# A change to a kernel

A Trainium2 kernel in Tile for eight cores. Each change is traced through the code before it is run; then its result is given, and at the end why.

## The inputs

From the reference program:

~~~python
kernel_name = 'mk_conv_attn_hybrid_d2_conv_nchw512_r4_289ad9'
~~~

The reference program's inputs, by name, type and shape, before any split over the cores:

~~~text
x: bfloat16 [16, 128, 16, 16]
L0_conv_Wq: bfloat16 [16, 128]
L0_conv_bq: bfloat16 [16]
L0_conv_Wk: bfloat16 [16, 128]
L0_conv_bk: bfloat16 [16]
L0_conv_Wv: bfloat16 [128, 128]
L0_conv_bv: bfloat16 [128]
L0_conv_gamma: bfloat16 [1]
L1_attn_Wq: bfloat16 [128, 128]
L1_attn_Wk: bfloat16 [128, 128]
L1_attn_Wv: bfloat16 [128, 128]
L1_attn_Wo: bfloat16 [128, 128]
L1_ffn_router_w: bfloat16 [128, 8]
L1_ffn_router_b: bfloat16 [8]
L1_ffn_w1: bfloat16 [8, 128, 256]
L1_ffn_b1: bfloat16 [8, 256]
L1_ffn_wg: bfloat16 [8, 256, 256]
L1_ffn_bg: bfloat16 [8, 256]
L1_ffn_wv: bfloat16 [8, 256, 256]
L1_ffn_bv: bfloat16 [8, 256]
L1_ffn_w2: bfloat16 [8, 256, 128]
L1_ffn_b2: bfloat16 [8, 128]
~~~

## The kernel

This version passes the check below.

~~~python
import contextlib
import ml_dtypes
import numpy as np
from concourse.libnrt import PhysicalAddress, get_dma_mask_from_physical, logical_to_physical_core_id
from concourse import mybir
ORDER = """
pQ00:0 st1 rp:1 pK00:2 pK01:3 v0:4 K00@A pQ01:5 Q00@V ln1 kr00_3@G kr00_2@V kr00_1@V Q01@A ns S2:0 kr00_0@G
sc1 V0@A S1:1 K01@A S0:5 M1 S3:4 kr01_0@G fl1:3 F0:2 F1:2 kr01_1@G aT1@A M0 S4:2 kr01_2@G v1:3 pQ11:1 M3
kr01_3@G V1@A q200:5 Q11@A S6:3 M2 q2c00@A pK11:4 pQ10:1 E1:5 K11@A M6 q201:0 Q10@A S7:4 kr11_0@G X1 M4 E0:1
kr11_2@G S12:3 q2c01@A kr11_1@G M7 pK10:5 X0 S5:2 kr11_3@G E3:0 K10@A M5 E2:1 X3 PV0:4 kr10_3@G S13:5 M12
PV1:4 X2 kr10_0@G q210:2 PV3:4 kr10_1@G M13 S11:0 q2c10@A S8:1 kr10_2@G E6:2 M11 z PV2:4 E7:5 X6 S9:3 M8 E5:0
X7 PV6:4 S10:2 M9 X5 E4:1 PV7:4 M10 S15:5 X4 wc PV5:4 q230:0 M15 S14:3 q2c30@A PV4:4 q220:2 nrm0 E13:0 q2c20@A
E12:5 X13 M14 E11:2 nfl0:4 X12 E10:1 ot0@V E9:0 X11 add0 q231:5 xr0@V X9 PV12:4 E8:3 q2c31@V PV13:4 X10 raw0
fst0 PV9:4 E14:5 X8 PV10:4 E15:1 xf0@V pow0 PV11:4 PV8:4 dot0 X15 sca@V F2:3 X14 PV15:4 score0 F3:3 ms0 F4:3
xfl0:3 PV14:4 F5:5 xT0@A F6:5 nrm1 F7:5 exs0 GQ0:3 tl GQ2:5 G0 GQ7:4 GQ1:1 nfl1:0 g0:2 dg01 ot1@V SI0 gx0 add1
gt0:0 SI7 GQ3:3 dg03 gtc0@V VQ0:2 xr1@V SI1 VQ1:4 AC0 g1:0 SI2 dg02 GQ4:1 gx1@A fst1 W0 T0 SI3 g3:2 AC1 VQ2:0
pow1 hi1@A g2:5 gx3@A GQ6:3 lo1@V GQ5:4 gx2@A AC2 scb@G hl1:2 W1 SI6 xf1@V VQ6:5 SI5 VQ5:0 AC6 dot1 VQ4:3 vc5
VQ7:4 ms1 score1 SI4 xfl1:5 W6 AC5 W2 xT1@A AC4 VQ3:1 tanh GQ8:5 vc3 GQ15:0 G1 GQ12:3 SI8 GQ13:2 AC3 W5 SI15
GQ14:5 W4 SI13 AC7 GQ11:0 dg11 SI14 g4:1 W3 gx4 SI12 W7 GQ9:5 dg13 SI11 yo0 g5:4 VQ9:1 SI9 gx5@V GQ10:3 dg12
VQ8:0 SI10 AC9 g7:5 VQ10:4 gx7@A gt1:2 AC8 VQ11:3 g6:1 vc11 VQ14:5 gtc1@V AC10 VQ15:0 gx6@A W8 AC11 W9 AC15
vc14 T1 VQ12:1 VQ13:4 AC14 AC12 W11 W15 AC13 W10 W12 W14 W13 yo1
"""
AXES = ("core_a", "core_b", "hbm")
F32 = mybir.dt.float32
F16 = mybir.dt.float16
BF16 = mybir.dt.bfloat16
ACT = mybir.ActivationFunctionType
ALU = mybir.AluOpType
AX = mybir.AxisListType
def input_shard_spec():
    s = {"x": (AXES, None, None, None)}
    for n in ("w1", "wg", "wv"):
        s["L1_ffn_" + n] = (AXES, None, None)
    for n in ("b1", "bg", "bv"):
        s["L1_ffn_" + n] = (AXES, None)
    return s
def _constants():
    eye = np.eye(128, dtype=np.float32)
    idx = np.arange(128)
    blk = (idx[:, None] // 4 == idx[None, :] // 4).astype(np.float32) * 0.25
    small = np.zeros((128, 4), np.float32)
    small[:, 1] = 1e-5
    small[:, 2] = (idx % 32 == 16).astype(np.float32)
    small[:, 3] = -0.5
    c32 = np.concatenate([blk, small], axis=1)
    dT = eye.copy()
    dT[127, :] = -1.0
    dT[:, 127] = 0.0
    e127 = np.zeros((128, 128), np.float32)
    e127[0, 127] = 1.0
    cbf = np.concatenate([eye, dT, e127], axis=1).astype(ml_dtypes.bfloat16)
    return c32, cbf, eye.astype(np.float16), eye
def kernel(tc, ins, outs):
    nc = tc.nc
    out = outs[0]
    groups = [list(range(8))]
    c32d, cbfd, cfhd, cidd = (nc.inline_tensor(a, name=n) for a, n in zip(_constants(), ("c32d", "cbfd", "cfhd", "cidd")))
    ET = mybir.EngineType
    with (
        tc.manual_schedule(engines={ET.PE, ET.DVE, ET.Activation, ET.Pool}),
        tc.sbuf_pool(name="const", bufs=1) as cp,
        tc.sbuf_pool(name="work", bufs=1) as wp,
        tc.sbuf_pool(name="rot", bufs=3) as rp,
        tc.psum_pool(name="pr", bufs=2) as prp,
        tc.psum_pool(name="b0", bufs=1) as bp0,
        tc.psum_pool(name="b1", bufs=1) as bp1,
        tc.psum_pool(name="b2", bufs=1) as bp2,
        tc.psum_pool(name="b3", bufs=1) as bp3,
        tc.psum_pool(name="b4", bufs=1) as bp4,
        tc.psum_pool(name="b5", bufs=1) as bp5,
    ):
        def bank(pool, name):
            return lambda shape, dt=F32: pool.tile(shape, dt, name=name, tag=name)
        pr = bank(prp, "pr")
        banks = [bank(p, f"b{i}") for i, p in enumerate((bp0, bp1, bp2, bp3, bp4, bp5))]
        pl, pm = banks[0], banks[1]
        def pair(i):
            n = [0]
            def f(shape, dt=F32):
                n[0] += 1
                return banks[i + n[0] % 2](shape, dt)
            return f
        pe, ps = pair(2), pair(4)
        mm = nc.tensor.matmul
        x = cp.tile([128, 2, 256], BF16, name="x")
        c32 = cp.tile([128, 132], F32, name="c32")
        idf_ = cp.tile([128, 128], F32, name="idf")
        cbf = cp.tile([128, 3, 128], BF16, name="cbf")
        idh = cp.tile([128, 128], F16, name="idh")
        l0w = cp.tile([128, 2, 128], BF16, name="l0w")
        l0T = cp.tile([128, 2, 4, 32], BF16, name="l0T")
        lkT = cp.tile([128, 16], BF16, name="lkT")
        cols = cp.tile([128, 2], BF16, name="cols")
        bkb = cp.tile([128, 16], BF16, name="bkb")
        bvb = cp.tile([128, 128], BF16, name="bvb")
        brow = cp.tile([128, 768], BF16, name="brow")
        rbb = cp.tile([128, 8], BF16, name="rbb")
        aw = cp.tile([128, 4, 128], BF16, name="aw")
        w1 = cp.tile([128, 256], BF16, name="w1")
        wgv = cp.tile([128, 2, 2, 256], BF16, name="wgv")
        rw = cp.tile([128, 8], BF16, name="rw")
        b2 = cp.tile([128, 128], BF16, name="b2")
        w2 = cp.tile([128, 8, 2, 128], BF16, name="w2")
        B1, BG = 0, 256
        blk, idf = c32[:, 0:128], idf_[:]
        zeps, eps, kone, mhalf = c32[:, 128:130], c32[:, 129:130], c32[:, 130:131], c32[:, 131:132]
        idb, dT, e127 = cbf[:, 0], cbf[:, 1], cbf[:, 2]
        V_, A_, G_, T_ = nc.vector, nc.scalar, nc.gpsimd, nc.tensor
        kT = wp.tile([128, 4, 4, 32], F16, name="kT")
        wqk = cp.tile([128, 2, 8, 32], BF16, name="wqk")
        wvo = cp.tile([128, 2, 128], BF16, name="wvo")
        Kms = [wp.tile([128, 2, 4, 256], F16, name=f"Km{b}") for b in range(2)]
        V = wp.tile([128, 4, 8, 17], F16, name="V")
        nms = [[wp.tile([128, 2, 4, 32], F16, name=f"nm{b}{g}") for g in range(2)] for b in range(2)]
        gts = [wp.tile([128, 256], F16, name=f"gt{b}") for b in range(2)]
        colf = cp.tile([128, 2], F32, name="colf")
        rwf = wp.tile([128, 8], F32, name="rwf")
        ones = wp.tile([128, 128], BF16, name="ones")
        wz = wp.tile([128, 256], BF16, name="wz")
        def warm(n, tile=None):
            t = pl([128, 256]) if tile is None else tile
            for _ in range(n):
                mm(t[:, 0:256], wz[:, 0:128], wz[:], start=True, stop=True)
        A_.preload_act_table_set("natural_log_exp_and_others")
        nc.sync.dma_start(out=x[:], in_=ins["x"].rearrange("b c h w -> c b (h w)"))
        A_.dma_start(out=c32[:], in_=c32d[:, :])
        V_.memset(l0w[:, 1], 0.0)
        V_.memset(wz[:], 0.0)
        V_.memset(l0T[:, 1], 0.0)
        V_.memset(brow[:], 0.0)
        V_.memset(Kms[0][:], 0.0)
        G_.dma_start(out=l0w[32:48, 1, :], in_=ins["L0_conv_Wq"][:, :])
        G_.dma_start(out=l0w[0:16, 1, :], in_=ins["L0_conv_Wk"][:, :])
        nc.sync.dma_start(out=cbf[:], in_=cbfd[:, :].rearrange("p (a c) -> p a c", a=3))
        A_.dma_start(out=l0w[:, 0, :], in_=ins["L0_conv_Wv"][:, :])
        nc.sync.dma_start(out=idh[:], in_=cfhd[:, :])
        G_.memset(cols[:], 0.0)
        G_.dma_start(out=bkb[:], in_=ins["L0_conv_bk"][:].unsqueeze(0).to_broadcast([128, 16]))
        G_.dma_start(out=bvb[:], in_=ins["L0_conv_bv"][:].unsqueeze(0).to_broadcast([128, 128]))
        for r in (0, 32, 64):
            G_.dma_start(out=cols[r:r + 16, 0:1], in_=ins["L0_conv_bq"][:].unsqueeze(1))
        G_.dma_start(out=cols[:, 1:2], in_=ins["L0_conv_gamma"][:].unsqueeze(0).to_broadcast([128, 1]))
        for i, n in enumerate(("Wq", "Wk", "Wv", "Wo")):
            nc.sync.dma_start(out=aw[:, i, :], in_=ins["L1_attn_" + n][:, :])
        nc.sync.dma_start(out=w1[:], in_=ins["L1_ffn_w1"].rearrange("e c h -> c (e h)"))
        nc.sync.dma_start(out=brow[0:1, B1:B1 + 256], in_=ins["L1_ffn_b1"][:, :])
        nc.sync.dma_start(out=wgv[:, :, 0], in_=ins["L1_ffn_wg"].rearrange("e (k p) f -> p (e k) f", p=128))
        nc.sync.dma_start(out=wgv[:, :, 1], in_=ins["L1_ffn_wv"].rearrange("e (k p) f -> p (e k) f", p=128))
        nc.sync.dma_start(out=brow[0:1, BG:BG + 256], in_=ins["L1_ffn_bg"][:, :])
        nc.sync.dma_start(out=brow[0:1, BG + 256:BG + 512], in_=ins["L1_ffn_bv"][:, :])
        nc.sync.dma_start(out=rw[:], in_=ins["L1_ffn_router_w"][:, :])
        nc.sync.dma_start(out=rbb[:], in_=ins["L1_ffn_router_b"][:].unsqueeze(0).to_broadcast([128, 8]))
        nc.sync.dma_start(out=idf_[:], in_=cidd[:, :])
        nc.sync.dma_start(out=w2[:], in_=ins["L1_ffn_w2"].rearrange("e (k p) d -> p e k d", p=128))
        Rs = [pr([128, 4, 128]) for _ in range(2)]
        xt = x[:].rearrange("p b (t n) -> p (b t) n", n=128)
        xn = wp.tile([128, 2, 256], F16, name="xn")
        xlo = wp.tile([128, 2, 256], F16, name="xlo")
        x32 = wp.tile([128, 2, 256], F32, name="x32")
        xnt = xn[:].rearrange("p b (t n) -> p (b t) n", n=128)
        xlot = xlo[:].rearrange("p b (t n) -> p (b t) n", n=128)
        sts = [wp.tile([128, 6], F32, name=f"st{b}") for b in range(2)]
        mvs = [wp.tile([128, 2], F32, name=f"mv{b}") for b in range(2)]
        gss = [wp.tile([128, 3], F32, name=f"gs{b}") for b in range(2)]
        grss = [wp.tile([128, 1], F32, name=f"grs{b}") for b in range(2)]
        warm(12)
        for b in range(2):
            V_.bn_stats(sts[b][:], x[:, b])
        for b in range(2):
            V_.bn_aggr(mvs[b][:], sts[b][:])
        for b in range(2):
            V_.scalar_tensor_tensor(mvs[b][:, 1:2], mvs[b][:, 0:1], mvs[b][:, 0:1], mvs[b][:, 1:2], op0=ALU.mult, op1=ALU.add)
        for t in range(4):
            mm(Rs[t // 2][:, t % 2], xt[:, t], idb, start=(t % 2 == 0), stop=False, skip_group_check=True)
        warm_t = pl([128, 256])
        warm(1, warm_t)
        l0p = pe([128, 2, 128], BF16)
        gps = [pm([128, 2]), ps([128, 2])]
        mm(gps[0][:], blk, mvs[0][:], start=True, stop=True)
        for i in (1, 0):
            T_.transpose(l0p[:, i], l0w[:, i], idb)
        mm(gps[1][:], blk, mvs[1][:], start=True, stop=True)
        warm(4, warm_t)
        V_.memset(kT[:], 0.0)
        V_.memset(wqk[:], 0.0)
        lnvs = [wp.tile([128, 1], F32, name=f"glnv{b}") for b in range(2)]
        def gn_stats(b):
            V_.tensor_tensor(gss[b][:, 0:2], gps[b][:], zeps, op=ALU.add)
            V_.scalar_tensor_tensor(gss[b][:, 2:3], gss[b][:, 0:1], gss[b][:, 0:1], gss[b][:, 1:2], op0=ALU.mult, op1=ALU.subtract)
            A_.activation(lnvs[b][:], gss[b][:, 2:3], ACT.Ln, scale=-1.0)
            A_.activation(grss[b][:], lnvs[b][:], ACT.Exp, scale=-0.5)
        def gn_apply(eng, dst, b):
            eng.tensor_scalar(dst, x[:, b], gss[b][:, 0:1], grss[b][:, 0:1], op0=ALU.subtract, op1=ALU.mult)
        gn_stats(0)
        V_.tensor_copy(lkT[:], l0p[:, 1, 0:16])
        V_.tensor_copy(l0T[:, 1, 0:3, 0:16], l0p[:, 1, 32:48].unsqueeze(1).to_broadcast([128, 3, 16]))
        A_.copy(l0T[:, 0].rearrange("p r d -> p (r d)"), l0p[:, 0])
        gn_stats(1)
        gn_apply(V_, xn[:, 0], 0)
        gn_apply(V_, xn[:, 1], 1)
        gn_apply(G_, x32[:, 0], 0)
        G_.tensor_tensor(xlo[:, 0], x32[:, 0], xn[:, 0], op=ALU.subtract)
        G_.memset(V[:], 1.0)
        for g in range(2):
            G_.memset(nms[0][g][:], 0.0)
        G_.memset(ones[:], 1.0)
        G_.tensor_copy(rwf[:], rw[:])
        G_.memset(b2[:], 0.0)
        for g in range(2):
            G_.memset(nms[1][g][:], 0.0)
        for b in range(2):
            G_.memset(gts[b][:], 0.0)
        G_.memset(Kms[1][:], 0.0)
        nc.sync.dma_start(out=b2[0:8, :], in_=ins["L1_ffn_b2"][:, :])
        vT = wp.tile([128, 4, 128], F16, name="vT")
        q = wp.tile([128, 4, 128], F16, name="q")
        vkT = wp.tile([128, 2, 128], F16, name="vkT")
        qb = [q[:, 2 * b:2 * b + 2].rearrange("p a b -> p (a b)") for b in range(2)]
        tt = [range(2 * b, 2 * b + 2) for b in range(2)]
        kps, vps, qps, vkps = [], [], [], []
        def l0_kv(b):
            kp = pm([128, 2, 16])
            vp = ps([128, 2, 128])
            for t in tt[b]:
                mm(kp[:, t - 2 * b], xnt[:, t], lkT[:], start=True, stop=True)
            for t in tt[b]:
                mm(vp[:, t - 2 * b], xnt[:, t], l0T[:, 0].rearrange("p r d -> p (r d)"), start=True, stop=True)
            V_.tensor_tensor(
                kT[:, 2 * b:2 * b + 2, 0:3, 0:16],
                kp[:].unsqueeze(2).to_broadcast([128, 2, 3, 16]),
                bkb[:].unsqueeze(1).unsqueeze(1).to_broadcast([128, 2, 3, 16]), op=ALU.add)
            A_.copy(vT[:, 2 * b:2 * b + 2], vp[:])
        def l0_q(b):
            qp = pe([128, 256])
            mm(qp[:], l0T[:, 1].rearrange("p r d -> p (r d)"), xn[:, b], start=True, stop=True)
            A_.activation(qb[b], qp[:], ACT.Identity, bias=colf[:, 0:1])
            qps.append(qp)
        def l0_qlo(b):
            V_.scalar_tensor_tensor(qb[b][32:64], qps[b][32:64], colf[32:64, 0:1], qb[b][32:64], op0=ALU.add, op1=ALU.subtract)
        def l0_vk(b):
            vkp = ps([128, 128])
            for t in tt[b]:
                mm(vkp[:], kT[:, t].rearrange("p r d -> p (r d)"), bvb[:], start=(t == 2 * b), stop=False)
            for t in tt[b]:
                mm(vkp[:], kT[:, t].rearrange("p r d -> p (r d)"), vT[:, t], start=False, stop=(t == 2 * b + 1))
            vkps.append(vkp)
        def l0_vkT(b):
            V_.tensor_scalar(vkT[:, b], vkps[b][:], colf[:, 1:2], None, op0=ALU.mult)
            V_.scalar_tensor_tensor(vkT[64:96, b], vkps[b][64:96], colf[64:96, 1:2], vkT[64:96, b], op0=ALU.mult, op1=ALU.subtract)
        def l0_add(b, src, last=False):
            for t in tt[b]:
                mm(Rs[b][:, t % 2], src[:, t], vkT[:, b] if last else idh[:], start=False, stop=last, skip_group_check=True)
        l0_kv(0)
        A_.copy(colf[:], cols[:])
        l0_q(0)
        l0_kv(1)
        l0_vk(0)
        l0_vkT(0)
        l0_q(1)
        l0_add(0, xnt)
        l0_add(0, xlot)
        l0_qlo(0)
        l0_add(1, xnt)
        gn_apply(V_, x32[:, 1], 1)
        mp = pl([128, 2, 128])
        w1m = wp.tile([128, 2, 128], F16, name="w1m")
        wown = wp.tile([128, 512], BF16, name="wown")
        wall = wp.tile([128, 8, 512], BF16, name="wall")
        for k in range(2):
            mm(mp[:, k], brow[:, B1 + 128 * k:B1 + 128 * k + 128], e127, start=(k == 0), stop=False, skip_group_check=True)
            mm(mp[:, k], w1[:, 128 * k:128 * k + 128], dT, start=False, stop=(k == 1), skip_group_check=True)
        A_.copy(w1m[:], mp[:])
        awp = pm([128, 4, 128], BF16)
        for i in range(4):
            T_.transpose(awp[:, i], aw[:, i], idb)
        awv = awp[:].rearrange("p i (h d) -> p i h d", d=16)
        A_.mul(wqk[:, 0, :, 0:16], awv[:, 0], 0.25)
        A_.copy(wqk[:, 1, :, 0:16], awv[:, 1])
        A_.copy(wvo[:], awp[:, 2:4])
        l0_add(0, q, True)
        l0_vk(1)
        def stats(src, name):
            mvt = wp.tile([128, 2, 2], F32, name=f"{name}mv")
            bss = [wp.tile([128, 6], F32, name=f"{name}bs{i}") for i in range(2)]
            for i in range(2):
                V_.bn_stats(bss[i][:], src[:, i])
            for i in range(2):
                V_.bn_aggr(mvt[:, i], bss[i][:])
            return mvt
        def rstd(mvt, name, pw=False):
            rs = wp.tile([128, 2], F32, name=f"{name}rs")
            t = wp.tile([128, 2], F32, name=f"{name}ve")
            if pw:
                V_.tensor_scalar(t[:], mvt[:, :, 1], 1e-5, None, op0=ALU.add)
                G_.tensor_tensor(rs[:], t[:], mhalf.to_broadcast([128, 2]), op=ALU.pow)
            else:
                A_.activation(t[:], mvt[:, :, 1], ACT.Ln, bias=eps)
                A_.activation(rs[:], t[:], ACT.Exp, scale=-0.5)
            return rs
        def scale(src, mvt, rs, name):
            xl = wp.tile([128, 2, 128], F16, name=f"{name}xl")
            for i in range(2):
                V_.tensor_scalar(xl[:, i], src[:, i], mvt[:, i, 0:1], rs[:, i:i + 1], op0=ALU.subtract, op1=ALU.mult)
            return xl
        def flip(xl, pool, eng, name):
            tp = pool([128, 2, 128], F16)
            for i in range(2):
                T_.transpose(tp[:, i], xl[:, i], idh[:])
            a = wp.tile([128, 256], F16, name=name)
            (eng.copy if eng is A_ else eng.tensor_copy)(a[:], tp[:].rearrange("p t n -> p (t n)"))
            return a
        m0 = stats(Rs[0], "a0")
        r0 = rstd(m0, "a0")
        V_.tensor_tensor(xlo[:, 1], x32[:, 1], xn[:, 1], op=ALU.subtract)
        l0_qlo(1)
        fp = pl([128, 512])
        mm(fp[:], e127, brow[:, BG:BG + 512], start=True, stop=False)
        for k in range(2):
            mm(fp[:], w1m[:, k], wgv[:, k].rearrange("p a f -> p (a f)"), start=False, stop=(k == 1))
        A_.copy(wown[:], fp[:])
        with tc.collective(replica_groups=groups, shared_outs=[wall[:]], sems=1) as cc:
            (recv,) = cc.sems
            inc = cc.remote_dma_broadcast_einops(wall[:], wown[:], remote_sem=recv, repeat="R p f -> S p R f")
            cc.wait_inc(recv, inc, acquire=[wall[:]])
        l0_add(1, xlot)
        aa = []
        xl0 = scale(Rs[0], m0, r0, "a0")
        l0_vkT(1)
        aa.append(flip(xl0, pm, A_, "at0"))
        l0_add(1, q, True)
        POOL_PRODUCTS, Q2_PARTS, SPLIT = (3, 5, 11, 14), [[(0, 1), (2, 3)], [(0, 1, 2, 3)], [(0, 1, 2, 3)], [(0, 1), (2, 3)]], (0, 1)
        ENG = {"A": A_, "V": V_, "G": G_}
        on = [None]
        def copy(dst, src):
            eng = ENG[on[0] or "A"]
            (eng.copy if eng is A_ else eng.tensor_copy)(dst, src)
        def sb(shape, dt, name):
            return [wp.tile(shape, dt, name=f"{name}{b}") for b in range(2)]
        Qs, Ks = sb([128, 2, 256], F16, "Q"), sb([128, 2, 256], F16, "K")
        xrs, xfs = sb([128, 2, 128], F32, "xr"), sb([128, 2, 128], F32, "xf")
        xhs = sb([128, 2, 128], F16, "xh")
        scs, tops, exs, msks, ds = (sb([128, 2, 8], F32, n) for n in ("sc", "top", "ex", "msk", "d"))
        zs, Gs = sb([128, 2, 1], F32, "z"), sb([128, 2, 8], F16, "G")
        ves, rss = sb([128, 2], F32, "fve"), sb([128, 2], F32, "frs")
        dgs = sb([128, 4, 2, 2, 128], F16, "dg")
        xTs, ons, ots, yos = sb([128, 256], F16, "fT"), sb([128, 2, 8, 16], F16, "on"), sb([128, 2, 128], F16, "ot"), sb([128, 256], BF16, "yo")
        rls = sb([128, 2, 8, 1], F32, "rl")
        th, om = (wp.tile([128, 2, 8], F32, name=n) for n in ("th", "om"))
        rwc = wp.tile([128, 8], F32, name="rwc")
        rwp = wp.tile([128, 2, 8], F16, name="rwp")
        hls = sb([128, 2, 2, 128], F16, "hl")
        hlT = sb([128, 2, 2, 128], F16, "hlT")
        every = wp.tile([128, 8, 256], BF16, name="every")
        last = [wp.tile([128, 3 + h, 256], BF16, name=f"last{h}") for h in range(2)]
        ov = out.rearrange("(r b) c h w -> b c r (h w)", b=2)
        aa.append(wp.tile([128, 256], F16, name="at1"))
        P = {}
        fills, alloc = {}, list(banks)
        def taking(k):
            def f(*a):
                fills.pop(k, None)
                return alloc[k](*a)
            return f
        for k in range(6):
            banks[k] = taking(k)
        units = [(b, g, j) for b in range(2) for g in range(2) for j in range(4)]
        q2of, ln1, mts, ys, pts, xgs, sgs, acs, vcs, left = {}, {}, {}, {}, {}, {}, {}, {}, {}, {}
        def flat(t):
            return t.rearrange("p h d -> p (h d)")
        def project(n, k, w):
            b, g = int(n[2]), int(n[3])
            P[n] = banks[k]([128, 256])
            mm(P[n][:], flat(wqk[:, w, 4 * g:4 * g + 4]), aa[b][:], start=True, stop=True)
        def s_pK(n, k):
            project(n, k, 1)
        def s_pQ(n, k):
            project(n, k, 0)
        def s_K(n, k):
            b, g = int(n[1]), int(n[2])
            if on[0] == "V":
                V_.tensor_scalar(Ks[b][:, g], P["p" + n][:], kone, None, op0=ALU.add)
            else:
                A_.activation(Ks[b][:, g], P["p" + n][:], ACT.Identity, bias=kone)
        def s_Q(n, k):
            b, g = int(n[1]), int(n[2])
            copy(Qs[b][:, g], P["p" + n][:])
        def s_kr(n, k):
            b, g, j = int(n[2]), int(n[3]), int(n[5])
            ENG[on[0]].tensor_copy(Kms[b][32 * j:32 * j + 32, g, j], Ks[b][32 * j:32 * j + 32, g])
        def s_v(n, k):
            b = int(n[1])
            P[n] = banks[k]([128, 2, 8, 16])
            for i in range(2):
                mm(flat(P[n][:, i]), aa[b][:, 128 * i:128 * i + 128], wvo[:, 0], start=True, stop=True)
        def s_V(n, k):
            b = int(n[1])
            copy(V[:, 2 * b:2 * b + 2, :, 0:16].rearrange("p t h d -> p (t h) d"), P[f"v{b}"][:].rearrange("p t h d -> p (t h) d"))
        def s_rp(n, k):
            P[n] = banks[k]([128, 8])
            mm(P[n][:], ones[:], rw[:], start=True, stop=True)
        def s_ns(n, k):
            V_.scalar_tensor_tensor(rwc[:], P["rp"][:], -1.0 / 128, rwf[:], op0=ALU.mult, op1=ALU.add)
        def s_wc(n, k):
            G_.tensor_copy(rwp[:, 0], rwc[:])
            G_.tensor_tensor(rwp[:, 1], rwc[:], rwp[:, 0], op=ALU.subtract)
        def s_st(n, k):
            ln1["m"] = stats(Rs[1], "a1")
        def s_ln(n, k):
            ln1["r"] = rstd(ln1["m"], "a1")
        def s_sc(n, k):
            if n == "sc1":
                ln1["x"] = scale(Rs[1], ln1["m"], ln1["r"], "a1")
                return
            b = "ab".index(n[2])
            for i in range(2):
                ENG[on[0]].tensor_scalar(xhs[b][:, i], xrs[b][:, i], mts[b][:, i, 0:1], rss[b][:, i:i + 1], op0=ALU.subtract, op1=ALU.mult)
        def transposes(n, k, srcs, rows=128):
            P[n] = banks[k]([128, 2, 128], F16)
            for i in range(2):
                T_.transpose(P[n][0:rows, i], srcs[i], idh[:])
        def s_fl(n, k):
            transposes(n, k, [ln1["x"][:, i] for i in range(2)])
        def s_aT(n, k):
            copy(aa[1][:], flat(P["fl1"][:]))
        def s_q2(n, k):
            gi = int(n[2])
            b, g = divmod(gi, 2)
            P[n] = banks[k]([128, 256])
            mm(P[n][:], flat(wqk[:, 0, 4 * g:4 * g + 4]), aa[b][:], start=True, stop=False, skip_group_check=True)
            for qt in range(2):
                mm(P[n][:, 128 * qt:128 * qt + 128], flat(nms[b][g][:, qt]), idh[:], start=False, stop=(qt == 1), skip_group_check=True)
        def s_q2c(n, k):
            gi, part = int(n[3]), int(n[4])
            t = wp.tile([128, 256], F16, name="q2t" + n[3:])
            copy(t[:], P["q2" + n[3:]][:])
            for j in Q2_PARTS[gi][part]:
                q2of[4 * gi + j] = t
        def s_S(n, k):
            b, g, j = units[int(n[1:])]
            P[n] = banks[k]([128, 2, 256])
            for qt in range(2):
                mm(P[n][:, qt], Qs[b][:, g, 128 * qt:128 * qt + 128], Kms[b][:, g, j], start=True, stop=True)
        def s_M(n, k):
            b, g, j = units[int(n[1:])]
            V_.tensor_reduce(nms[b][g][:, :, j, 16], P["S" + n[1:]][:], axis=AX.X, op=ALU.max, negate=True)
        def s_E(n, k):
            u = int(n[1:])
            b, g, j = units[u]
            P[n] = banks[k]([128, 2, 256])
            for kt in range(2):
                mm(P[n][:, kt], Kms[b][:, g, j, 128 * kt:128 * kt + 128], q2of[u][:], start=True, stop=True)
        def s_X(n, k):
            u = int(n[1:])
            pts[u] = wp.tile([128, 2, 256], F16, name=f"pt{u}")
            A_.activation(pts[u][:], P[f"E{u}"][:], ACT.Exp)
        def s_PV(n, k):
            u = int(n[2:])
            b, g, j = units[u]
            h = 4 * g + j
            if f"ops{b}" not in P:
                P[f"ops{b}"] = banks[k]([128, 2, 8, 17])
            for qt in range(2):
                for kt in range(2):
                    mm(P[f"ops{b}"][:, qt, h], pts[u][:, kt, 128 * qt:128 * qt + 128], V[:, 2 * b + kt, h], start=(kt == 0), stop=(kt == 1))
        def s_nrm(n, k):
            b = int(n[3])
            o = P[f"ops{b}"]
            V_.reciprocal(rls[b][:], o[:, :, :, 16:17])
            V_.tensor_tensor(ons[b][:], o[:, :, :, 0:16], rls[b][:].to_broadcast([128, 2, 8, 16]), op=ALU.mult)
        def s_nfl(n, k):
            transposes(n, k, [flat(ons[int(n[3])][:, i]) for i in range(2)])
        def s_ot(n, k):
            b = int(n[2])
            copy(ots[b][:], P[f"nfl{b}"][:])
        def s_add(n, k):
            b = int(n[3])
            for qt in range(2):
                mm(Rs[b][:, qt], ots[b][:, qt], wvo[:, 1], start=False, stop=True, skip_group_check=True)
        def s_xr(n, k):
            b = int(n[2])
            copy(xrs[b][:], Rs[b][:, 0:2])
        def s_hi(n, k):
            b = int(n[2])
            copy(hls[b][:, 0], xrs[b][:])
        def s_lo(n, k):
            b = int(n[2])
            ENG[on[0]].tensor_tensor(hls[b][:, 1], xrs[b][:], hls[b][:, 0], op=ALU.subtract)
        def s_hl(n, k):
            b = int(n[2])
            P[n] = banks[k]([128, 2, 2, 128], F16)
            for h in range(2):
                for i in range(2):
                    T_.transpose(P[n][:, h, i], hls[b][:, h, i], idh[:])
        def s_raw(n, k):
            b = int(n[3])
            for i in range(2):
                T_.transpose(Rs[b][:, 2 + i], xrs[b][:, i], idf)
        def s_fst(n, k):
            b = int(n[3])
            mts[b] = stats(xrs[b], f"f{b}")
            if b == 1:
                V_.tensor_scalar(ves[b][:], mts[b][:, :, 1], 1e-5, None, op0=ALU.add)
        def s_pow(n, k):
            b = int(n[3])
            if b == 0:
                A_.activation(ves[b][:], mts[b][:, :, 1], ACT.Ln, bias=eps)
                A_.activation(rss[b][:], ves[b][:], ACT.Exp, scale=-0.5)
            else:
                G_.tensor_tensor(rss[b][:], ves[b][:], mhalf.to_broadcast([128, 2]), op=ALU.pow)
        def s_xf(n, k):
            b = int(n[2])
            if SPLIT[b]:
                copy(hlT[b][:], P[f"hl{b}"][:])
            else:
                copy(xfs[b][:], Rs[b][:, 2:4])
        def s_dot(n, k):
            b = int(n[3])
            for i in range(2):
                o = Rs[b][:, 0, 8 * i:8 * i + 8]
                if SPLIT[b]:
                    for j, (h, w) in enumerate(((0, 0), (1, 0), (0, 1))):
                        mm(o, hlT[b][:, h, i], rwp[:, w], start=(j == 0), stop=(j == 2), skip_group_check=True)
                else:
                    mm(o, xfs[b][:, i], rwc[:], start=True, stop=True)
        def s_ms(n, k):
            G_.memset(xhs[int(n[2])][:, :, 127:128], 1.0)
        def s_score(n, k):
            b = int(n[5])
            for i in range(2):
                V_.scalar_tensor_tensor(scs[b][:, i], Rs[b][:, 0, 8 * i:8 * i + 8], rss[b][:, i:i + 1], rbb[:], op0=ALU.mult, op1=ALU.add)
            for i in range(2):
                V_.max(tops[b][:, i], scs[b][:, i])
            V_.tensor_tensor(ds[b][:], scs[b][:], tops[b][:, :, 0:1].to_broadcast([128, 2, 8]), op=ALU.subtract)
            V_.tensor_tensor(msks[b][:], scs[b][:], tops[b][:, :, 1:2].to_broadcast([128, 2, 8]), op=ALU.is_ge)
        def s_exs(n, k):
            A_.activation(exs[0][:], ds[0][:], ACT.Exp)
        def s_tanh(n, k):
            A_.activation(th[:], ds[1][:], ACT.Tanh, scale=0.5)
        def s_G(n, k):
            b = int(n[1])
            if b == 1:
                V_.tensor_scalar(om[:], th[:], -1.0, 1.0, op0=ALU.mult, op1=ALU.add)
                V_.reciprocal(om[:], om[:])
                V_.scalar_tensor_tensor(exs[1][:], th[:], 1.0, om[:], op0=ALU.add, op1=ALU.mult)
            V_.reduce_sum(zs[b][:], exs[b][:], axis=AX.X)
            V_.reciprocal(zs[b][:], zs[b][:])
            for i in range(2):
                V_.scalar_tensor_tensor(Gs[b][:, i], exs[b][:, i], zs[b][:, i], msks[b][:, i], op0=ALU.mult, op1=ALU.mult)
        def s_dg(n, k):
            b, e2 = int(n[2]), int(n[3])
            G_.tensor_tensor(
                dgs[b][:, e2],
                idh[:].unsqueeze(1).unsqueeze(1).to_broadcast([128, 2, 2, 128]),
                Gs[b][:, :, 2 * e2:2 * e2 + 2].unsqueeze(3).to_broadcast([128, 2, 2, 128]),
                op=ALU.mult,
            )
        def s_xfl(n, k):
            transposes(n, k, [xhs[int(n[3])][:, i] for i in range(2)])
        def s_xT(n, k):
            b = int(n[2])
            copy(xTs[b][:], flat(P[f"xfl{b}"][:]))
        def s_gt(n, k):
            transposes(n, k, [Gs[int(n[2])][:, i] for i in range(2)], 8)
        def s_gtc(n, k):
            b = int(n[3])
            copy(gts[b][0:8, :], flat(P[f"gt{b}"][0:8]))
        def s_g(n, k):
            p = int(n[1])
            b, e2 = divmod(p, 4)
            gb = P[n] = banks[k]([128, 2, 2, 128])
            for t in range(2):
                if e2 == 0:
                    for i in range(2):
                        mm(gb[:, t, i], Gs[b][:, t, i:i + 1].to_broadcast([128, 128]), idh[:], start=True, stop=True)
                else:
                    mm(flat(gb[:, t]), xhs[b][:, t], flat(dgs[b][:, e2, t]), start=True, stop=True)
        def s_gx(n, k):
            p = int(n[2])
            b, e2 = divmod(p, 4)
            xgs[p] = wp.tile([128, 2, 2, 128], F16, name=f"xg{p}")
            xgv = xgs[p][:].rearrange("p e t n -> p t e n")
            if e2 == 0:
                V_.tensor_tensor(xgv, P[f"g{p}"][:], xTs[b][:].rearrange("p (t n) -> p t n", t=2).unsqueeze(2).to_broadcast([128, 2, 2, 128]), op=ALU.mult)
            else:
                copy(xgv, P[f"g{p}"][:])
        def s_GQ(n, k):
            b, i = divmod(int(n[2:]), 8)
            P[n] = banks[k]([128, 2, 256])
            for f in range(2):
                mm(P[n][:, f], wall[:, i, 128 * f:128 * f + 128], xTs[b][:], start=True, stop=True)
        def s_SI(n, k):
            e = int(n[2:])
            sgs[e] = wp.tile([128, 2, 256], BF16, name=f"sg{e}")
            A_.activation(sgs[e][:], P[f"GQ{e}"][:], ACT.Silu)
        def s_VQ(n, k):
            e = int(n[2:])
            P[n] = banks[k]([128, 2, 256])
            for f in range(2):
                mm(P[n][:, f], wall[:, e % 8, 256 + 128 * f:384 + 128 * f], xgs[e // 2][:, e % 2].rearrange("p t n -> p (t n)"), start=True, stop=True)
        def s_vc(n, k):
            e = int(n[2:])
            vcs[e] = wp.tile([128, 2, 256], BF16, name=f"vc{e}")
            A_.copy(vcs[e][:], P[f"VQ{e}"][:])
        def s_AC(n, k):
            e = int(n[2:])
            acs[e] = wp.tile([128, 2, 256], BF16, name=f"ac{e}")
            if e in POOL_PRODUCTS:
                G_.tensor_tensor(acs[e][:], vcs[e][:], sgs[e][:], op=ALU.mult)
            else:
                V_.tensor_tensor(acs[e][:], P[f"VQ{e}"][:], sgs[e][:], op=ALU.mult)
        def s_W(n, k):
            e = int(n[1:])
            b, i = divmod(e, 8)
            if b not in ys:
                ys[b], left[b] = pr([128, 256]), 9
            left[b] -= 1
            for f in range(2):
                mm(ys[b][:], w2[:, i, f], acs[e][:, f], start=(left[b] == 8 and f == 0), stop=(left[b] == 0 and f == 1), skip_group_check=True)
        def s_T(n, k):
            b = int(n[1])
            left[b] -= 1
            mm(ys[b][:], b2[:], gts[b][:], start=False, stop=(left[b] == 0), skip_group_check=True)
        def s_F(n, k):
            if k not in fills:
                fills[k] = alloc[k]([128, 256])
            warm(1, fills[k])
        steps = {n[2:]: f for n, f in locals().items() if n.startswith("s_")}
        with contextlib.ExitStack() as stack:
            def s_z(n, k):
                for h in range(2):
                    G_.memset(last[h][:], 0.0)
            def s_tl(n, k):
                A_.preload_act_table_set("silu_and_others")
                P["cc"] = stack.enter_context(tc.collective(replica_groups=groups, shared_outs=[every[:], last[0][:], last[1][:]], sems=3))
            def s_yo(n, k):
                b, cc = int(n[2]), P["cc"]
                res = hlT[b][:, 0].rearrange("p t n -> p (t n)") if SPLIT[b] else flat(xfs[b])
                V_.tensor_tensor(yos[b][:], ys[b][:], res, op=ALU.add)
                if b == 1:
                    for arm in tc.SwitchCoreId([ET.Pool], n=128):
                        r = arm.logical % 8
                        phys = [logical_to_physical_core_id(arm.logical - r + i, arm.node_id_4) for i in range(8)]
                        masks = [get_dma_mask_from_physical(p, phys[0]) for p in phys]
                        root = PhysicalAddress.from_phys(phys[0], node_id=arm.node_id_4)
                        if r > 0:
                            cc.remote_dma(last[r // 4][:, r - (1, 4)[r // 4]], yos[1][:], remote_sem=cc.sems[1 + r // 4], pid=root.pnc, routing_id=arm.pa.rid, dma_engine_mask=masks[r])
                        else:
                            for h in range(2):
                                cc.wait_inc(cc.sems[1 + h], sum(m.bit_count() for m in masks[(1, 4)[h]:4 * h + 4]), acquire=[last[h][:]])
                    A_.dma_start(out=ov[1, :, 0], in_=yos[1][:])
                    for h in range(2):
                        nc.sync.dma_start(out=ov[1, :, (1, 4)[h]:4 * h + 4], in_=last[h][:])
                    return
                inc = cc.remote_dma_broadcast_einops(every[:], yos[0][:], remote_sem=cc.sems[0], repeat="R p f -> S p R f")
                cc.wait_inc(cc.sems[0], inc, acquire=[every[:]])
                nc.sync.dma_start(out=ov[0], in_=every[:])
            steps["yo"], steps["tl"], steps["z"] = s_yo, s_tl, s_z
            for tok in ORDER.split():
                tok, _, eng = tok.partition("@")
                n, _, k = tok.partition(":")
                on[0] = eng or None
                stem = max((s for s in steps if n.startswith(s) and n[len(s):][:1] in ("", *"0123456789ab")), key=len)
                steps[stem](n, int(k) if k else None)
~~~

## The check

Each version is built for the chip and then run in the instruction-level simulator with its race detector on. The run must end, and the outputs must be finite and agree with the reference within bounds. A version can fail by a data race, a semaphore race, a deadlock, NaN or inf, wrong values, a read of memory that it has not written, or a refusal by the build. The simulator fills memory that was never written with NaN and refuses most reads of bytes that still belong to an earlier tile. Tile gives a tile its slot at its first write; tiles of one tag take their slots in the order in which the code first writes them, while other ready work may be reordered; a deadlock over slots is found when the kernel is built. The race detector takes semaphore waits and drains, with what follows from them, as order. Queue order serves between TensorE's matmuls and transposes, except in the row-tile case below; on another engine it does not order a compute instruction's write after an earlier compute instruction's read, whatever the distance. It also counts as data races, when nothing orders them, two engines on one PSUM bank and 32-partition quadrant, reads included; two matmuls from different row tiles of one tiling mode into one bank and quadrant; and two Pool instructions in which different Q7 cores both read or both write the same 16 partitions, the cores being counted from each operand's start partition. A wait on an engine's compute instruction covers its earlier compute instructions. Most reads of SBUF or PSUM bytes last written under another tensor's name are refused, padding included.

## Change 1, to the kernel above

~~~diff
--- before.py
+++ after.py
@@ -4,21 +4,21 @@
 from concourse.libnrt import PhysicalAddress, get_dma_mask_from_physical, logical_to_physical_core_id
 from concourse import mybir
 ORDER = """
-pQ00:0 st1 rp:1 pK00:2 pK01:3 v0:4 K00@A pQ01:5 Q00@V ln1 kr00_3@G kr00_2@V kr00_1@V Q01@A ns S2:0 kr00_0@G
-sc1 V0@A S1:1 K01@A S0:5 M1 S3:4 kr01_0@G fl1:3 F0:2 F1:2 kr01_1@G aT1@A M0 S4:2 kr01_2@G v1:3 pQ11:1 M3
-kr01_3@G V1@A q200:5 Q11@A S6:3 M2 q2c00@A pK11:4 pQ10:1 E1:5 K11@A M6 q201:0 Q10@A S7:4 kr11_0@G X1 M4 E0:1
-kr11_2@G S12:3 q2c01@A kr11_1@G M7 pK10:5 X0 S5:2 kr11_3@G E3:0 K10@A M5 E2:1 X3 PV0:4 kr10_3@G S13:5 M12
-PV1:4 X2 kr10_0@G q210:2 PV3:4 kr10_1@G M13 S11:0 q2c10@A S8:1 kr10_2@G E6:2 M11 z PV2:4 E7:5 X6 S9:3 M8 E5:0
-X7 PV6:4 S10:2 M9 X5 E4:1 PV7:4 M10 S15:5 X4 wc PV5:4 q230:0 M15 S14:3 q2c30@A PV4:4 q220:2 nrm0 E13:0 q2c20@A
-E12:5 X13 M14 E11:2 nfl0:4 X12 E10:1 ot0@V E9:0 X11 add0 q231:5 xr0@V X9 PV12:4 E8:3 q2c31@V PV13:4 X10 raw0
-fst0 PV9:4 E14:5 X8 PV10:4 E15:1 xf0@V pow0 PV11:4 PV8:4 dot0 X15 sca@V F2:3 X14 PV15:4 score0 F3:3 ms0 F4:3
-xfl0:3 PV14:4 F5:5 xT0@A F6:5 nrm1 F7:5 exs0 GQ0:3 tl GQ2:5 G0 GQ7:4 GQ1:1 nfl1:0 g0:2 dg01 ot1@V SI0 gx0 add1
-gt0:0 SI7 GQ3:3 dg03 gtc0@V VQ0:2 xr1@V SI1 VQ1:4 AC0 g1:0 SI2 dg02 GQ4:1 gx1@A fst1 W0 T0 SI3 g3:2 AC1 VQ2:0
-pow1 hi1@A g2:5 gx3@A GQ6:3 lo1@V GQ5:4 gx2@A AC2 scb@G hl1:2 W1 SI6 xf1@V VQ6:5 SI5 VQ5:0 AC6 dot1 VQ4:3 vc5
-VQ7:4 ms1 score1 SI4 xfl1:5 W6 AC5 W2 xT1@A AC4 VQ3:1 tanh GQ8:5 vc3 GQ15:0 G1 GQ12:3 SI8 GQ13:2 AC3 W5 SI15
-GQ14:5 W4 SI13 AC7 GQ11:0 dg11 SI14 g4:1 W3 gx4 SI12 W7 GQ9:5 dg13 SI11 yo0 g5:4 VQ9:1 SI9 gx5@V GQ10:3 dg12
-VQ8:0 SI10 AC9 g7:5 VQ10:4 gx7@A gt1:2 AC8 VQ11:3 g6:1 vc11 VQ14:5 gtc1@V AC10 VQ15:0 gx6@A W8 AC11 W9 AC15
-vc14 T1 VQ12:1 VQ13:4 AC14 AC12 W11 W15 AC13 W10 W12 W14 W13 yo1
+pQ01:0 st1 rp:1 pK00:2 v0:3 pK01:4 K00@A pQ00:5 Q01@V ln1 kr00_2@G Q00@V K01@A kr00_3@G ns sc1 S2:5 V0@A
+kr00_0@G S3:4 kr01_0@G M2 S0:3 kr00_1@G fl1:1 S4:0 kr01_1@G M3 aT1@A S1:2 kr01_2@G pQ11:1 M0 v1:5 kr01_3@G
+q201:4 Q11@A V1@A M1 pQ10:1 q2c01@A S7:3 Q10@A pK10:5 E2:4 M7 K10@A q200:1 X2 E3:2 M4 kr10_1@G pK11:5 S6:3
+q2c00@A kr10_3@G S5:4 K11@A M6 kr10_2@G E1:1 X3 kr10_0@G E0:0 M5 S10:5 kr11_0@G X1 S9:3 PV3:2 M10 X0 PV2:2
+q210:4 S8:1 q2c10@A M9 S12:0 PV1:2 E5:4 M12 E4:5 X5 E7:3 kr11_1@V PV0:2 kr11_3@V X4 E6:0 M8 S13:4 X7 PV5:2
+PV4:2 M13 S15:5 X6 q220:1 PV7:2 M15 S11:3 q2c20@A PV6:2 q230:0 nrm0 E8:1 E9:5 X8 F0:4 q2c30@V nfl0:2 F1:4
+kr11_2@V X9 ot0@V E12:0 z M11 S14:4 X12 add0 E13:5 M14 xr0@A q221:3 X13 PV12:0 PV8:0 fst0 raw0 q2c21@A PV9:0
+q231:4 wc PV13:0 xf0@V E11:3 pow0 q2c31@V E10:5 X11 dot0 sca@V X10 E15:4 score0 PV11:0 ms0 E14:3 X15 PV10:0
+xfl0:5 F2:2 X14 xT0@V PV15:0 F3:2 GQ5:5 exs0 tl PV14:0 G0 GQ0:3 GQ7:2 GQ4:4 nrm1 dg01 g0:1 gx0 SI0 GQ1:0 SI4
+dg02 nfl1:3 VQ0:1 ot1@V SI5 g1:4 AC0 add1 SI1 dg03 VQ1:3 g2:5 xr1@V gx1@A gt0:1 AC1 GQ3:0 gtc0@A W0 hi1@G SI3
+VQ3:4 fst1 lo1@G W1 SI7 g3:3 GQ2:0 AC3 gx2@A pow1 hl1:1 GQ6:2 SI2 xf1@V W3 scb@V VQ5:4 SI6 VQ4:0 AC5 gx3@A
+dot1 ms1 VQ2:2 T0 vc4 xfl1:1 score1 VQ6:3 xT1@A W5 AC4 VQ7:0 AC6 GQ10:1 tanh vc7 GQ9:4 G1 GQ8:5 SI10 GQ14:3
+AC7 W6 SI8 GQ13:1 GQ15:0 SI9 W4 AC2 SI15 dg13 g4:5 W7 gx4 SI13 gt1:4 W2 GQ12:0 gtc1@A dg11 yo0 g7:1 SI14 VQ8:4
+gx7@A VQ9:5 AC8 GQ11:3 dg12 SI12 g5:2 AC9 VQ15:1 gx5@A VQ14:4 W8 AC15 SI11 g6:5 VQ10:2 AC14 gx6@A VQ11:3 T1
+vc10 W9 AC11 VQ12:4 VQ13:5 AC10 AC12 W14 W11 AC13 W15 W12 W10 W13 yo1
 """
 AXES = ("core_a", "core_b", "hbm")
 F32 = mybir.dt.float32
@@ -328,7 +328,7 @@
         l0_vkT(1)
         aa.append(flip(xl0, pm, A_, "at0"))
         l0_add(1, q, True)
-        POOL_PRODUCTS, Q2_PARTS, SPLIT = (3, 5, 11, 14), [[(0, 1), (2, 3)], [(0, 1, 2, 3)], [(0, 1, 2, 3)], [(0, 1), (2, 3)]], (0, 1)
+        POOL_PRODUCTS, Q2_PARTS, SPLIT = (4, 7, 10), [[(0, 1), (2, 3)], [(0, 1, 2, 3)], [(0, 1), (2, 3)], [(0, 1), (2, 3)]], (0, 1)
         ENG = {"A": A_, "V": V_, "G": G_}
         on = [None]
         def copy(dst, src):
@@ -354,6 +354,15 @@
         last = [wp.tile([128, 3 + h, 256], BF16, name=f"last{h}") for h in range(2)]
         ov = out.rearrange("(r b) c h w -> b c r (h w)", b=2)
         aa.append(wp.tile([128, 256], F16, name="at1"))
+        nmp = {}
+        for gi, parts in enumerate(Q2_PARTS):
+            for part, js in enumerate(parts):
+                nm_ = nms[gi // 2][gi % 2]
+                if part:
+                    nm_ = wp.tile([128, 2, 4, 32], F16, name=f"nmx{gi}{part}")
+                    G_.memset(nm_[:], 0.0)
+                nmp[gi, part] = nm_
+                nmp.update({("u", 4 * gi + j): nm_ for j in js})
         P = {}
         fills, alloc = {}, list(banks)
         def taking(k):
@@ -428,7 +437,7 @@
             P[n] = banks[k]([128, 256])
             mm(P[n][:], flat(wqk[:, 0, 4 * g:4 * g + 4]), aa[b][:], start=True, stop=False, skip_group_check=True)
             for qt in range(2):
-                mm(P[n][:, 128 * qt:128 * qt + 128], flat(nms[b][g][:, qt]), idh[:], start=False, stop=(qt == 1), skip_group_check=True)
+                mm(P[n][:, 128 * qt:128 * qt + 128], flat(nmp[gi, int(n[3])][:, qt]), idh[:], start=False, stop=(qt == 1), skip_group_check=True)
         def s_q2c(n, k):
             gi, part = int(n[3]), int(n[4])
             t = wp.tile([128, 256], F16, name="q2t" + n[3:])
@@ -442,7 +451,7 @@
                 mm(P[n][:, qt], Qs[b][:, g, 128 * qt:128 * qt + 128], Kms[b][:, g, j], start=True, stop=True)
         def s_M(n, k):
             b, g, j = units[int(n[1:])]
-            V_.tensor_reduce(nms[b][g][:, :, j, 16], P["S" + n[1:]][:], axis=AX.X, op=ALU.max, negate=True)
+            V_.tensor_reduce(nmp["u", int(n[1:])][:, :, j, 16], P["S" + n[1:]][:], axis=AX.X, op=ALU.max, negate=True)
         def s_E(n, k):
             u = int(n[1:])
             b, g, j = units[u]
~~~

### Trace

1. Hunks in diff order.
 - ORDER is rewritten: the issue order on the PE, DVE, Activation and Pool queues, the PSUM tags b0 to b5 (one slot each), and the `@` engines of the copies.
 - `POOL_PRODUCTS` goes from (3, 5, 11, 14) to (4, 7, 10), and `Q2_PARTS[2]` is split into (0,1) and (2,3).
 - A new `nmp` table adds three [128,2,4,32] F16 tiles, `nmx01`, `nmx21` and `nmx31`, each with a Pool memset.
 - `s_q2` reads `nmp[gi, part]`, and `s_M` writes `nmp["u", unit]`.

2. Token census: is anything dropped or doubled?
 - S, M, E, X, GQ, SI, VQ, AC and W each give 16 distinct indices. For example S is 2,3,0,4,1,7,6,5,10,9,8,12,13,15,11,14, and VQ is 0,1,3,5,4,2,6,7,8,9,15,14,10,11,12,13.
 - kr has all 16 tokens, and dg has 01,02,03,13,11,12. The vc tokens are vc4, vc7 and vc10, which equal the new `POOL_PRODUCTS`.
 - q2 has 00,01,10,20,21,30,31 with matching q2c tokens, as the new `Q2_PARTS` needs. Complete.

3. Split maxima: does any q2 read a column before its M wrote it?
 - Part (2,3) of gi 0 is q201, which reads `nmx01`. M2 and M3 precede q201:4. M0 and M1 precede q200:1.
 - gi 1: M7, M4, M6, M5 all precede q210:4.
 - gi 2: M9 and M8 precede q220:1. M10 and M11 precede q221:3; M11 is two tokens ahead of add0, and q221 comes after xr0.
 - gi 3: M12 and M13 precede q230:0. M15 and M14 precede q231:4.
 - Each q2c precedes its E: q2c01 before E2 and E3, q2c00 before E1 and E0, q2c10 before E5, q2c20 before E8, q2c30 before E12, q2c21 before E11, q2c31 before E15.

4. Unwritten columns: does a part's tile hold garbage for other heads? `G_.memset(nm_[:], 0.0)` covers each new tile whole, and `nms` was set whole earlier. In s_E the stationary `Kms[b][:, g, j]` is zero outside rows 32j to 32j+31, so only head j's rows count. `q2of[4 * gi + j] = t` gives each head its own part. The values stand.

5. The memsets are Pool writes before DVE writes of the same tiles, all on tracked tiles, so Tile places the wait. The extra space is three times 512 B plus 512 B for `q2t21`, less one 1 KiB vc tile: 1 KiB per partition. Small.

6. Bank 0, each tile with its last reader before the next tile: pQ01/Q01, S4/M4, E0/X0, S12/M12, E6/X6, q230/q2c30, E12/X12, then ops1 from PV12 through PV14 with nrm1, GQ1/SI1, GQ3/SI3, GQ2/SI2, VQ4/vc4, VQ7/vc7, GQ15/SI15, GQ12/SI12. In the text the reader always precedes the next writer.

7. Bank 1: rp/ns, fl1/aT1, pQ11/Q11, pQ10/Q10, q200/q2c00, E1/X1, S8/M8, q220/q2c20, E8/X8, g0/gx0, VQ0/AC0, gt0/gtc0, hl1/xf1, xfl1/xT1, GQ10/SI10, GQ13/SI13, g7/gx7, VQ15/AC15. No overlap.

8. Bank 2: pK00/K00, S1/M1, E3/X3, then ops0.
 - The ops0 order is PV3,2,1,0,5,4,7,6, each after its X, and nrm0 follows PV6. Then nfl0/ot0.
 - F2 and F3 share one fill tile, since `if k not in fills` fails on the second. `fills.pop` runs at GQ7.
 - Then GQ7/SI7, GQ6/SI6, VQ2/AC2, g5/gx5, VQ10/vc10. Closed.

9. Bank 3: v0/V0, S0/M0, S7/M7, S6/M6, S9/M9, E7/X7, S11/M11, q221/q2c21, E11/X11, E14/X14, GQ0/SI0, nfl1/ot1, VQ1/AC1, g3/gx3, VQ6/AC6, GQ14/SI14, GQ11/SI11, VQ11/AC11.
 Bank 4: pK01/K01, S3/M3, q201/q2c01, E2/X2, S5/M5, q210/q2c10, E5/X5, S13/M13, F0 with F1, S14/M14, q231/q2c31, E15/X15, GQ4/SI4, g1/gx1, VQ3/AC3, VQ5/AC5, GQ9/SI9, gt1/gtc1, VQ8/AC8, VQ14/AC14, VQ12/AC12.
 Bank 5: pQ00/Q00, S2/M2, v1/V1, pK10/K10, pK11/K11, S10/M10, E4/X4, S15/M15, E9/X9, E13/X13, E10/X10, xfl0/xT0, GQ5/SI5, g2/gx2, GQ8/SI8, g4/gx4, VQ9/AC9, g6/gx6, VQ13/AC13.
 Every dependency points backward in the text, so in-order queues cannot form a slot cycle.

10. Pool `pr`, two slots: `ys[0]` is first written by W0, after score0, the last reader of `Rs[0]`. `ys[1]` is first written by W8, after score1. Counts: W0,W1,W3,T0,W5,W6,W4,W7,W2 are nine, starting at left 8 and stopping on W2. W8,T1,W9,W14,W11,W15,W12,W10,W13 are nine, stopping on W13. yo0 and yo1 follow.

11. S operands: kr00_2 precedes S2, kr00_3 S3, kr00_0 S0, kr00_1 S1, and kr01_3 S7. kr10_2, kr10_1 and kr10_0 precede S10, S9 and S8. kr11_1 on DVE precedes S13, kr11_3 S15, and kr11_2 S14. `Kms[1]` was zeroed by Pool long before, so the DVE writes over tracked bytes.

12. Engine moves: may the new engines touch these operands?
 - hi1@G and lo1@G read `xrs[1]` and `hls`, both SBUF. The Trainium skill's PSUM page bars GpSimd from PSUM, and no `@G` token names PSUM. Both run on all 128 partitions from 0, so the same cores meet the same partitions.
 - kr00_1 and kr00_2 on Pool start at 32 and 64, the same starts as kr01_1 and kr01_2, so between these copies the cores agree. `Kms[0]` was cleared by DVE.
 - xr0@A, gtc0@A and gtc1@A read PSUM into SBUF on ScalarE, which is legal.

13. Expert path: gx1 precedes VQ3 and VQ2, gx2 precedes VQ5 and VQ4, gx3 precedes VQ6, gx4 precedes VQ8, gx7 precedes VQ15, gx5 precedes VQ10, gx6 precedes VQ12. dg13 precedes g7, dg11 precedes g5, dg12 precedes g6. Each SI precedes its AC: SI2 before AC2, SI11 before AC11. vc4, vc7 and vc10 precede their Pool products.

14. Router and tables: xr0, fst0, raw0, xf0, pow0, dot0, sca, score0, ms0 and xfl0 run in a sound order. For b=1, xr1, hi1, lo1, hl1, xf1 and dot1 do as well, with pow1 before scb and ms1 before xfl1. All Exp and Ln steps, X14 and exs0 included, precede tl, which loads the Silu set. z precedes tl. Collective code and its waits are unaltered.

15. Forecast: no fault was found. The riskiest new access is q221 reading `nmx21` beside M10 and M11; it closes by the whole-tile memset and by `nmp["u", int(n[1:])]` putting both units in that tile before q221. The check should be passed.

Verdict before the run: it passes the check (chance of passing: 91 in 100).

### Result

The version passed the check.

## Why change 1 passed

A near version deadlocked:

~~~text
concourse.bass_interp.DeadlockException: Deadlock detected!
Tile nm01_429 (needed by I-430, InstMemset from kernel.py::363) is waiting for a slot of tag 'nm01' (without tag= or offset=, a tile's tag is its name) of pool 'work' (bufs=1); all of that tag's slots are held by nm01_152.
If the tiles on a line above must be live at the same time, raise bufs= for their tag or give some of them another tag.
Core 0, ins I-432, InstMemset from kernel.py::363 deadlocked waiting for instruction I-430, InstMemset from kernel.py::363 to start in instruction I-432
[cut]
~~~

From that version to this one:

~~~diff
--- before.py
+++ after.py
@@ -358,10 +358,10 @@
         for gi, parts in enumerate(Q2_PARTS):
             for part, js in enumerate(parts):
-                tile_ = nms[gi // 2][gi % 2]
+                nm_ = nms[gi // 2][gi % 2]
                 if part:
-                    tile_ = wp.tile([128, 2, 4, 32], F16, name=f"nm{gi}{part}")
-                    G_.memset(tile_[:], 0.0)
-                nmp[gi, part] = tile_
-                nmp.update({("u", 4 * gi + j): tile_ for j in js})
+                    nm_ = wp.tile([128, 2, 4, 32], F16, name=f"nmx{gi}{part}")
+                    G_.memset(nm_[:], 0.0)
+                nmp[gi, part] = nm_
+                nmp.update({("u", 4 * gi + j): nm_ for j in js})
         P = {}
         fills, alloc = {}, list(banks)
~~~

Three SBUF tiles join pool `work` (`bufs=1`), where, as the message states, a tile without `tag=` takes its name as tag. `nms` already holds `name=f"nm{b}{g}"`: nm00, nm01, nm10, nm11. The name `f"nmx{gi}{part}"` gives nmx01, nmx21 and nmx31, so each tile has a slot of its own.

The near version wrote `name=f"nm{gi}{part}"`. For `gi` 0, part 1 that is nm01, the tag of `nms[0][1]`; nm21 and nm31 would have collided with nothing. The message names it: nm01_429, needed by the InstMemset I-430, waits for the slot that nm01_152 holds.

That old tile is still needed: M4 to M7 write it through `nmp["u", ...]` and q210 reads it. These depend on the S4 to S7 products, which read `Kms[0]` after the `kr01_0@G` to `kr01_3@G` copies, placed behind `G_.memset` on Pool. So the memset likely waits for users that wait for copies queued behind it; the message prints only that I-432, another memset, waits for I-430 to start. With nmx01 the memset needs no release. The build found this deadlock, so no program reached a chip.

The column values also hold: each new tile is cleared whole, and every M of a part precedes its q2 token.

The trace in hindsight. The pass was forecast, but the easiest break was never tested: step 5 weighed size and tracking, and no step compared the new names with `nms` in pool `work`. Steps 3 and 4 carried the dataflow.

Step 3, "M11 is two tokens ahead of add0": it is three ahead (S14 and X12 lie between). Its conclusion stands.

Step 9, "in-order queues cannot form a slot cycle": true of the PSUM banks counted, but not shown for the kernel; the near version has the same ORDER and deadlocked over an SBUF tag.

Recounted without fault: step 5's 1 KiB, the bank lists, and step 10's nine tokens (eight W and one T) per `ys`. The pass settles, for the simulator only, the Pool moves of step 12.

To carry over. When a change adds tiles with generated names to a `bufs=1` pool whose tags default to names, expand the f-string for every index and compare it with the names already live there.
